# A change to a kernel

A Trainium2 kernel in raw Bass. Each change is traced through the code before it is run; then its result is given, and at the end why.

## The inputs

The reference program's inputs, by name, type and shape:

~~~text
L0_attn_x: float32 [8, 512, 128]
L0_attn_W_qkv: float32 [128, 384]
L0_ffn_gate_weight: float32 [32, 128]
L0_ffn_e_score_correction_bias: float32 [32]
L0_ffn_experts_gate_up: float32 [32, 128, 128]
L0_ffn_experts_down: float32 [32, 128, 64]
L0_ffn_shared_gate_w: float32 [128, 128]
L0_ffn_shared_up_w: float32 [128, 128]
L0_ffn_shared_down_w: float32 [128, 128]
L1_attn_q_w: float32 [128, 128]
L1_attn_q_b: float32 [128]
L1_attn_k_w: float32 [128, 128]
L1_attn_k_b: float32 [128]
L1_attn_v_w: float32 [128, 128]
L1_attn_v_b: float32 [128]
L1_attn_o_w: float32 [128, 128]
L1_attn_o_b: float32 [128]
L1_attn_qn_scale: float32 [128]
L1_attn_kn_scale: float32 [128]
L1_ffn_w_gate: int32 [384, 128]
L1_ffn_w_up: int32 [384, 128]
L1_ffn_w_down: int32 [128, 384]
~~~

## The kernel

This version passes the check below. Parts that the changes do not touch are left out, as marked.

~~~python
from contextlib import ExitStack
import concourse.bass as bass
from concourse import mybir
F32 = mybir.dt.float32
F32R = mybir.dt.float32r
BF16 = mybir.dt.bfloat16
U32 = mybir.dt.uint32
I32 = mybir.dt.int32
ALU = mybir.AluOpType
ACT = mybir.ActivationFunctionType
AX = mybir.AxisListType
P = 128
NB = 8
T = 512
NT = T // P
H = 16
HD = P // H
HG = 4
NG = H // HG
CT = P // HG
PARTS = 3
PAIRS = 6
QKR = PAIRS * HD
MXR = QKR + PARTS
HALF = P // 2
UN = 2
NU = NG * NT * (HG // UN)
PSLOTS = 4
NE = NG * NT
E = 32
EI = 64
NPAIR = E // 2
FF = NPAIR + 1
TOPG, TOPK, NGRP = 4, 6, 8
ROUTE_SCALE = 2.5
HID = 384
NH3 = HID // P
LN_EPS = 1e-5
RMS_EPS = 1e-8
RENORM_EPS = 1e-8
WEIGHT_SCALE = 1.0 / 127.0
S1_N = H * NT
FB = 3
LATE = 8
HH = H // 2
V_AT, Q_AT, K_AT = 16, 24, 34
MT_AT = (48, 11)
OT_AT = (29, 46, 62, 9)
STATS_AT, NORM_AT = 16, 21
LOOP_U = 12
LOOP_U1 = 16
V1_AT, RMS_AT, SCALE_AT = 2, 16, 19
FRONT_AT = (18, 20, 22, 24, 26, 28)
TURN_AT, ALL_AT, PROJECT_AT, NORM1_AT, X_AT = 4, 6, 8, 10, 15
ATT1_SHAPES = {"w": [P, 6, P], "bqk": [P, 4], "norm_scale": [P, 2], "vb": [P, P], "ob": [P, P], "cos": [P, T],
               "sin": [P, T]}
GUEST_AT = {"v": V_AT, "q": Q_AT, "k": K_AT, "max0": MT_AT[0], "max1": MT_AT[1],
            "o0": OT_AT[0], "o1": OT_AT[1], "o2": OT_AT[2], "o3": OT_AT[3]}
TURNS = [t for n in range(S1_N) for t in [g for g, at in GUEST_AT.items() if at == n] + [n]]
BANK = {t: i % FB for i, t in enumerate(TURNS)}
def exists(turn, b):
    if not isinstance(b, int):
        return True
    if isinstance(turn, int):
        first, last = (1, NB) if turn < LATE else (0, NB - 1)
    else:
        first, last = {"q": (0, NB - 2), "k": (0, NB - 2), "v": (0, NB - 1), "max0": (0, NB - 1),
                       "o3": (2, NB)}.get(turn, (1, NB))
    return first <= b <= last
def score_of(turn, b):
    return (b, turn + S1_N - LATE) if turn < LATE else (b + 1, turn - LATE)
def turn_before(turn, b):
    order = TURNS[:TURNS.index(turn)]
    for back in range(2):
        for t in reversed(order):
            if BANK[t] == BANK[turn] and exists(t, b - back):
                return t, back
        order = TURNS
    return None
def turns_of(u, second):
    return [t for n in s1_range(u, second) for t in TURNS if t == n or GUEST_AT.get(t) == n]
def s1_range(u, second):
    at = lambda k: -(-S1_N * k // (2 * NU))
    return range(at(2 * u + second), at(2 * u + second + 1))
def layernorm_buffers(ctx, nc, name):
    def sb(n, shape):
        return ctx.enter_context(nc.sbuf_tensor(f"{name}_{n}", shape, F32))
    def sem(n):
        return ctx.enter_context(nc.semaphore(f"{name}_{n}"))
    return {"st": sb("st", [P, NT, 6]), "mv": sb("mv", [P, NT, 2]), "ve": sb("ve", [P, NT]),
            "rstd": sb("rstd", [P, NT]), "gate": sb("gate", [P, 1]),
            "dve": sem("ln_dve"), "pool": sem("ln_pool"), "x_done": sem("x_done")}
def layernorm_stats(nc, dve, ln, b, y):
    for k in range(NT):
        nc.vector.bn_stats(ln["st"][:, k, :], y[:, k, :]).then_inc(ln["dve"], 1)
    dve.wait_ge(ln["dve"], 2 * NT * b + NT)
    nc.vector.memset(ln["gate"][:, :], 0.0)
    for k in range(NT):
        nc.vector.bn_aggr(ln["mv"][:, k, :], ln["st"][:, k, :]).then_inc(ln["dve"], 1)
def layernorm_apply(nc, dve, g, ln, b, y):
    X = g["X"]
    dve.wait_ge(ln["pool"], 2 * b + 2)
    for k in range(NT):
        ins = nc.vector.tensor_scalar(X[:, b, k, :], y[:, k, :], ln["mv"][:, k, 0:1], ln["rstd"][:, k:k + 1],
                                      ALU.subtract, ALU.mult)
    ins.then_inc(ln["x_done"], 1)
def layernorm_pool(nc, pool, g, ln, b):
    pool.wait_ge(ln["dve"], 2 * NT * (b + 1))
    nc.gpsimd.tensor_tensor(ln["ve"][:, :], ln["mv"][:, :, 1], g["eps"][:, :], ALU.add).then_inc(ln["pool"], 1)
    pool.wait_ge(ln["pool"], 2 * b + 1)
    nc.gpsimd.tensor_tensor(ln["rstd"][:, :], ln["ve"][:, :], g["neg_half"][:, :], ALU.pow).then_inc(ln["pool"], 1)
def s1_place(n):
    return 2 * (n // (2 * NT)) + n % 2, n // 2 % NT
def stack_rows(tile, h, n_rows):
    return tile[HALF * (h % 2):HALF * (h % 2) + n_rows, h // 2, :]
def write_pairs(sp, scratch, parts, n, done):
    dst = scratch.rearrange("r p t -> p r t")
    for k in range(2):
        src = parts[:, n, 0:2, :] if n == 0 else parts[:, n, 1 + k:2 + k, :].broadcast_to([P, 2, T])
        sp.dma_start(dst[:, 2 * k:2 * k + 2, :], src).then_inc(done, 16)
    sp.dma_start(dst[:, 4:6, :], parts[:, n, 0:3:2, :]).then_inc(done, 16)
def read_pairs(sp, scratch, dst, grp, done):
    for i in range(2):
        src = bass.AP(tensor=scratch.tensor, offset=(i * HH + 2 * grp) * T, ap=[[H * T, QKR], [1, 2 * T]])
        sp.dma_start(dst[HALF * i:HALF * i + QKR, 2 * grp:2 * grp + 2, :], src).then_inc(done, 16)
def split_in_parts(eng, ops, src, rest, parts, k, split, parts_done, zero=None):
    first, last = (0, 2) if k % 2 == 0 else (2, 0)
    def copy(dst, a):
        if zero is None:
            return ops.tensor_copy(dst, a)
        return ops.tensor_tensor(dst, a, zero, ALU.add)
    copy(parts[:, first, :], src).then_inc(split, 1)
    eng.wait_ge(split, 3 * k + 1)
    ops.tensor_tensor(rest, src, parts[:, first, :], ALU.subtract).then_inc(split, 1)
    eng.wait_ge(split, 3 * k + 2)
    copy(parts[:, 1, :], rest).then_inc(split, 1)
    eng.wait_ge(split, 3 * k + 3)
    ops.tensor_tensor(parts[:, last, :], rest, parts[:, 1, :], ALU.subtract).then_inc(parts_done, 1)
def walk(eng, units, loop_u=LOOP_U, qk_first=False):
    if qk_first:
        units(-2, 0, 0, NU, True, False, False, False)
    units(-1, 1, 0, NU, True, True, False, False)
    units(0, 0, 0, loop_u, False, True, True, False)
    with eng.Fori(0, (NB - 2) // 2) as i:
        for q in range(2):
            units(2 * i + q, q, loop_u, NU, True, True, True, False)
            units(2 * i + q + 1, 1 - q, 0, loop_u, False, True, True, True)
    units(NB - 2, 0, loop_u, NU, False, True, True, False)
    units(NB - 1, 1, 0, loop_u, False, False, True, True)
    units(NB - 1, 1, loop_u, NU, False, False, True, False)
def attention0(nc, g, x_t, w_qkv, load_more, more_in):
    X, ident = g["X"], g["ident"]
    scratch = [[nc.dram_tensor(f"parts_{n}{i}", [PAIRS, P, T], BF16).ap() for i in range(2)] for n in "qk"]
    with ExitStack() as ctx:
        def sb(name, shape, dt=F32):
            return ctx.enter_context(nc.sbuf_tensor("a0_" + name, shape, dt))
        def sem(name):
            return ctx.enter_context(nc.semaphore("a0_" + name))
        w = sb("w", [P, 3, P])
        xt = [sb(f"xt{i}", [P, T]) for i in range(2)]
        qk = sb("qk", [P, 2, T])
        rest = sb("rest", [P, 2, T])
        parts = sb("parts", [P, 2, PARTS, T], BF16)
        qs = [sb(f"qs{i}", [P, HH, T], BF16) for i in range(2)]
        ks = [sb(f"ks{i}", [P, HH, T], BF16) for i in range(2)]
        va = [sb(f"va{i}", [P, NT, H, CT]) for i in range(2)]
        prob = sb("prob", [P, PSLOTS, UN, T])
        osb = sb("osb", [P, 2, T])
        nmax = sb("nmax", [P, 2, 2, HH * NT // 2])
        mrest = sb("mrest", [P, 2, HH * NT // 2])
        msplit = sb("msplit", [P, 2, PARTS, HH * NT // 2], BF16)
        mparts = sb("mparts", [HH * NT * PARTS, P], BF16)
        identb = sb("identb", [P, P], BF16)
        rec = sb("rec", [P, NT, HG])
        att = sb("att", [P, NT, P])
        ln = layernorm_buffers(ctx, nc, "a0")
        ps_s = ctx.enter_context(nc.psum_tensor("a0_ps_s", [P, 2, UN, T], F32))
        ps_f = ctx.enter_context(nc.psum_tensor("a0_ps_f", [P, FB, T], F32))
        ps_o = ctx.enter_context(nc.psum_tensor("a0_ps_o", [P, T], F32))
        w_in, x_in, xt_in = sem("w_in"), g["x_in"], [sem(f"xt_in{i}") for i in range(2)]
        cleared = sem("cleared")
        q_done, k_done, v_done = sem("q_done"), sem("k_done"), sem("v_done")
        q_taken, k_taken, v_taken = sem("q_taken"), sem("k_taken"), sem("v_taken")
        split, parts_done = sem("split"), sem("parts_done")
        parts_out, fill_in, max_in = sem("parts_out"), sem("fill_in"), sem("max_in")
        stack_in = [sem(f"stack_in{i}") for i in range(NG)]
        s1_done, max_done = sem("s1_done"), sem("max_done")
        mt_done, mt_chain, mt_parts, mt_copied = (sem(f"mt_{n}") for n in ("done", "chain", "parts", "copied"))
        s2_done, exp_done, pv_done = sem("s2_done"), sem("exp_done"), sem("pv_done")
        o_taken, ot_done, rec_done, att_done, sum_done = (
            sem(n) for n in ("o_taken", "ot_done", "rec_done", "att_done", "sum_done"))
        S2_C, EXP_C, PV_C, O_C, OT_C, ATT_C = NU, 2, PSLOTS // 2, 1, 2, 1
        PARTS_C, OUT_C, MAX_C, MP_C = 2, 6 * 16, 2 * 16, 2
        def turned_max(half_no):
            return ps_f[0:HH * NT * PARTS, BANK[f"max{half_no}"], :].bitcast(BF16)[:, 0:P]
        block = ctx.enter_context(nc.Block())
        @block.sync
        def _(sp):
            def load_xt(b, p):
                sp.dma_start(xt[p][:, :], x_t[:, bass.ds(b * T, T)]).then_inc(xt_in[p], 16)
            def parts_to_dram(b, p):
                for n in range(2):
                    sp.wait_ge(parts_done, 2 * b + n + 1 + PARTS_C)
                    write_pairs(sp, scratch[n][p], parts, n, parts_out)
            def stack(b, p, grp, before=False):
                if before:
                    sp.wait_ge(s2_done, NU * (b - 2) + (grp + 1) * (NU // NG) + S2_C)
                for n, dst in ((0, qs), (1, ks)):
                    read_pairs(sp, scratch[n][p], dst[p], grp, stack_in[grp])
            def max_rows(b, p, half_no):
                sp.wait_ge(mt_copied, 2 * b + half_no + 1)
                for i in range(2):
                    sp.dma_start(qs[p][HALF * i + QKR:HALF * i + MXR, half_no * HH // 2:(half_no + 1) * HH // 2, :],
                                 mparts[i * PARTS * HH * NT // 2:(i + 1) * PARTS * HH * NT // 2, :]).then_inc(max_in, 16)
            def step(b, p, qk_on, front, back):
                if back:
                    max_rows(b, p, 1)
                if front and back:
                    stack(b + 1, 1 - p, NG - 1, True)
                if qk_on:
                    sp.wait_ge(v_done, b + 1)
                    load_xt(b + 2, p)
                    parts_to_dram(b + 2, p)
                if front:
                    max_rows(b + 1, 1 - p, 0)
                if qk_on:
                    sp.wait_ge(parts_out, OUT_C * (b + 3) + OUT_C)
                    for grp in range(NG - 1):
                        stack(b + 2, p, grp, True)
            load_xt(0, 0)
            sp.dma_start(w[:, :, :], w_qkv.rearrange("d (a c) -> d a c", a=3)).then_inc(w_in, 16)
            load_xt(1, 1)
            for i in range(2):
                for half in range(2):
                    src = bass.AP(tensor=g["fill"].tensor, offset=0, ap=[[0, PARTS], [1, HH * T]])
                    sp.dma_start(ks[i][HALF * half + QKR:HALF * half + MXR, :, :], src).then_inc(fill_in, 16)
            parts_to_dram(0, 0)
            sp.wait_ge(parts_out, OUT_C + OUT_C)
            for grp in range(NG):
                stack(0, 0, grp)
            sp.dma_start(X[:, :, :, :], g["x"].rearrange("b (k p) d -> p b k d", p=P)).then_inc(x_in, 16)
            parts_to_dram(1, 1)
            max_rows(0, 0, 0)
            sp.wait_ge(parts_out, 2 * OUT_C + OUT_C)
            for grp in range(NG - 1):
                stack(1, 1, grp)
            load_more(sp)
            with sp.Fori(0, (NB - 2) // 2) as i:
                step(2 * i, 0, True, True, True)
                step(2 * i + 1, 1, True, True, True)
            step(NB - 2, 0, False, True, True)
            step(NB - 1, 1, False, False, True)
            more_in(sp)
        @block.scalar
        def _(act):
            def take(dst, src, ready, value, done):
                act.wait_ge(ready, value)
                nc.scalar.activation(dst, src, ACT.Copy).then_inc(done, 1)
            def take_v(b, p):
                take(va[p][:, :, :, 0:HD],
                     ps_f[:, BANK["v"], :].rearrange("p (k h d) -> p k h d", k=NT, h=H), v_done, b + 1, v_taken)
            def take_qk(b, n):
                act.wait_ge(parts_done, 2 * b + n - 1 + PARTS_C)
                take(qk[:, n, :], ps_f[:, BANK["qk"[n]], :], (q_done, k_done)[n], b + 1, (q_taken, k_taken)[n])
            def take_o(b, grp):
                act.wait_ge(ot_done, NG * b + grp - 1 + OT_C)
                take(osb[:, grp % 2, :], ps_o[:, :], pv_done, NE * b + NT * (grp + 1) + PV_C, o_taken)
            def take_max(b, half_no):
                k = 2 * b + half_no
                act.wait_ge(max_in, MAX_C * k + MAX_C)
                take(mparts[:, :], turned_max(half_no), mt_done, k + 1, mt_copied)
            def units(b, p, u0, u1, qk_on, front, back, tail):
                for u in range(u0, u1):
                    if back:
                        act.wait_ge(s2_done, NU * b + u + 1 + S2_C)
                        if u % 2 == 0:
                            act.wait_ge(pv_done, NE * b + u // 2 - PSLOTS // 2 + 1 + PV_C)
                        nc.scalar.activation(prob[:, u % PSLOTS, :, :], ps_s[:, u % 2, :, :], ACT.Exp,
                                             scale=float(P) ** -0.5).then_inc(exp_done, 1)
                    for second in range(2):
                        if second and u % 8 == 1 and (back if u > 8 else tail):
                            take_o(*((b, u // 8 - 1) if u > 8 else (b - 1, NG - 1)))
                        for t in turns_of(u, second):
                            if front and t == "v":
                                take_v(b + 1, 1 - p)
                            if qk_on and t == "q":
                                take_qk(b + 2, 0)
                            if qk_on and t == "k":
                                take_qk(b + 2, 1)
                            if front and t == "max0":
                                take_max(b + 1, 0)
                            if back and t == "max1":
                                take_max(b, 1)
            act.sem_inc(exp_done, EXP_C)
            act.sem_inc(o_taken, O_C)
            act.wait_ge(cleared, 5)
            take_qk(0, 0)
            take_qk(0, 1)
            walk(act, units)
            take_o(NB - 1, NG - 1)
        @block.tensor
        def _(pe):
            pe.sem_inc(s2_done, S2_C)
            pe.sem_inc(pv_done, PV_C)
            pe.sem_inc(ot_done, OT_C)
            pe.wait_ge(w_in, 16)
            def turn_max(b, half_no):
                pe.wait_ge(mt_parts, 2 * b + half_no + 1 + MP_C)
                nc.tensor.transpose(turned_max(half_no), msplit[:, :, :, :], identb[:, :]).then_inc(mt_done, 1)
            def v_product(b, p):
                pe.wait_ge(xt_in[p], 8 * (b - p) + 16)
                for kt in range(NT):
                    mm = nc.tensor.matmul(ps_f[:, BANK["v"], kt * P:(kt + 1) * P], xt[p][:, kt * P:(kt + 1) * P],
                                          w[:, 2, :], start=True, stop=True)
                mm.then_inc(v_done, 1)
            def qk_product(b, p, n):
                pe.wait_ge(xt_in[p], 8 * (b - p) + 16)
                nc.tensor.matmul(ps_f[:, BANK["qk"[n]], :], w[:, n, :], xt[p][:, :], start=True,
                                 stop=True).then_inc((q_done, k_done)[n], 1)
            def s1(b, p, n, bank):
                h, qt = s1_place(n)
                if n % (S1_N // NG) == 0:
                    pe.wait_ge(stack_in[h // HG], 64 * (b + 1))
                nc.tensor.matmul(ps_f[:, bank, :], stack_rows(qs[p], h, QKR)[:, qt * P:(qt + 1) * P],
                                 stack_rows(ks[p], h, QKR), start=True, stop=True).then_inc(s1_done, 1)
            def free_bank(b, t):
                before = turn_before(t, b)
                if before is None:
                    return
                t, b = before[0], b - before[1]
                if isinstance(t, int):
                    pe.wait_ge(max_done, S1_N * b + t - LATE + 1)
                elif t in "qk":
                    pe.wait_ge(q_taken if t == "q" else k_taken, b + 2)
                elif t == "v":
                    pe.wait_ge(v_taken, b + 1)
                elif t in ("max0", "max1"):
                    pe.wait_ge(mt_copied, 2 * b + (t == "max0"))
                else:
                    pe.wait_ge(att_done, NG * (b - 1) + (int(t[1]) + 1) % NG + ATT_C)
            def take_turn(b, p, t, qk_on, front, back, tail):
                if isinstance(t, int):
                    if back if t < LATE else front:
                        free_bank(b, t)
                        score_b, n = score_of(t, b - 1)
                        s1(score_b, 1 - p if t < LATE else p, n, BANK[t])
                elif t == "v":
                    if front:
                        free_bank(b, t)
                        v_product(b, p)
                elif t in "qk":
                    if qk_on:
                        free_bank(b, t)
                        qk_product(b + 1, 1 - p, "qk".index(t))
# ... lines 355 to 369 left out
            def s2(b, p, u):
                grp, kt, pair = u // (2 * NT), u // 2 % NT, u % 2
                if u in (0, NU // 2):
                    pe.wait_ge(max_in, MAX_C * (2 * b + u // (NU // 2) + 1) + MAX_C)
                pe.wait_ge(exp_done, NU * b + u - 1 + EXP_C)
                for i in range(UN):
                    h = grp * HG + pair * UN + i
                    mm = nc.tensor.matmul(ps_s[:, u % 2, i, :], stack_rows(ks[p], h, MXR)[:, kt * P:(kt + 1) * P],
                                          stack_rows(qs[p], h, MXR), start=True, stop=True)
                mm.then_inc(s2_done, 1)
            def pv(b, p, e):
                grp, kt = e // NT, e % NT
                if e == 0:
                    pe.wait_ge(v_taken, b + 1)
                if kt == 0:
                    pe.wait_ge(o_taken, NG * b + grp + O_C)
                pe.wait_ge(exp_done, NU * b + 2 * e + 2 + EXP_C)
                for j in range(HG):
                    mm = nc.tensor.matmul(ps_o[j * CT:(j + 1) * CT, :], va[p][:, kt, grp * HG + j, :],
                                          prob[:, (2 * e + j // UN) % PSLOTS, j % UN, :],
                                          start=(kt == 0), stop=(kt == NT - 1))
                mm.then_inc(pv_done, 1)
            def turn_o(b, grp):
                pe.wait_ge(o_taken, NG * b + grp + 1 + O_C)
                for qt in range(NT):
                    mm = nc.tensor.transpose(ps_f[:, BANK[f"o{grp}"], qt * P:(qt + 1) * P],
                                             osb[:, grp % 2, qt * P:(qt + 1) * P], ident[:, :])
                mm.then_inc(ot_done, 1)
            def units(b, p, u0, u1, qk_on, front, back, tail):
                for u in range(u0, u1):
                    if back:
                        s2(b, p, u)
                    for second in range(2):
                        if second and u % 2 and (back if u > 1 else tail):
                            if u > 1:
                                pv(b, p, u // 2 - 1)
                            else:
                                pv(b - 1, 1 - p, NE - 1)
                        for t in turns_of(u, second):
                            take_turn(b + 1, 1 - p, t, qk_on, front, back, tail)
            qk_product(0, 0, 0)
            if BANK["q"] == BANK["k"]:
                pe.wait_ge(q_taken, 1)
            qk_product(0, 0, 1)
            pe.wait_ge(q_taken, 1)
            pe.wait_ge(k_taken, 1)
            pe.wait_ge(g["consts_in"], 16)
            pe.wait_ge(cleared, 5)
            pe.wait_ge(fill_in, 4 * 16)
            walk(pe, units)
            pv(NB - 1, 1, NE - 1)
            pe.wait_ge(att_done, NG * NB - 1 + ATT_C)
            turn_o(NB - 1, NG - 1)
        @block.vector
        def _(dve):
            dve.sem_inc(max_in, MAX_C)
            dve.sem_inc(att_done, ATT_C)
            dve.wait_ge(g["consts_in"], 16)
            nc.vector.tensor_copy(identb[:, :], ident[:, :]).then_inc(cleared, 1)
            for i in range(2):
                nc.vector.memset(va[i][:, :, :, HD + 1:CT], 0.0).then_inc(cleared, 1)
                nc.vector.memset(va[i][:, :, :, HD:HD + 1], 1.0).then_inc(cleared, 1)
            def reduce_max(b, n, bank):
                h, qt = s1_place(n)
                half_no, col = h // HH, h % HH // 2 * NT + qt
                if n % (S1_N // 2) == 0:
                    dve.wait_ge(mt_parts, 2 * b + half_no - 1 + MP_C)
                dve.wait_ge(s1_done, S1_N * b + n + 1)
                nc.vector.tensor_reduce(nmax[:, half_no, h % 2, col:col + 1], ps_f[:, bank, :], AX.X, ALU.max,
                                        negate=True).then_inc(max_done, 1)
            def divide(b, grp):
                o = ps_f[:, BANK[f"o{grp}"], :].rearrange("p (k j c) -> p k j c", k=NT, c=CT)
                dve.wait_ge(ot_done, NG * b + grp + 1 + OT_C)
                dve.wait_ge(att_done, NG * b + grp + ATT_C)
                nc.vector.reciprocal(rec[:, :, :], o[:, :, :, HD]).then_inc(rec_done, 1)
                dve.wait_ge(rec_done, NG * b + grp + 1)
                dst = att[:, :, grp * HG * HD:(grp + 1) * HG * HD].rearrange("p k (j c) -> p k j c", c=HD)
                nc.vector.tensor_tensor(dst, o[:, :, :, 0:HD],
                                        rec[:, :, :].unsqueeze(3).broadcast_to([P, NT, HG, HD]),
                                        ALU.mult).then_inc(att_done, 1)
            def stats(b):
                dve.wait_ge(sum_done, b + 1)
                layernorm_stats(nc, dve, ln, b, att)
            def units(b, p, u0, u1, qk_on, front, back, tail):
                for u in range(u0, u1):
                    for second in range(2):
                        for t in turns_of(u, second):
                            if back and t in ("o0", "o1", "o2"):
                                divide(b, int(t[1]))
                            if tail and t == "o3":
                                divide(b - 1, NG - 1)
                            if tail and t == STATS_AT:
                                stats(b - 1)
                            if tail and t == NORM_AT:
                                layernorm_apply(nc, dve, g, ln, b - 1, att)
                            if isinstance(t, int) and (back if t < LATE else front):
                                reduce_max(*score_of(t, b), BANK[t])
            for n in range(2):
                dve.wait_ge((q_taken, k_taken)[n], 1)
                split_in_parts(dve, nc.vector, qk[:, n, :], rest[:, n, :], parts[:, n, :, :], n, split, parts_done)
            walk(dve, units)
            divide(NB - 1, NG - 1)
            stats(NB - 1)
            layernorm_apply(nc, dve, g, ln, NB - 1, att)
        @block.gpsimd
        def _(pool):
            pool.sem_inc(parts_done, PARTS_C)
            pool.sem_inc(parts_out, OUT_C)
            pool.sem_inc(mt_parts, MP_C)
            def split_max(b, half_no):
                k = 2 * b + half_no
                src = nmax[:, half_no, :, :]
                zero = g["zero"][:, :].unsqueeze(2).broadcast_to(list(mrest.shape))
                pool.wait_ge(mt_done, k)
                pool.wait_ge(max_done, S1_N * b + S1_N // 2 * (half_no + 1))
                nc.gpsimd.tensor_tensor(msplit[:, :, 0, :], src, zero, ALU.add).then_inc(mt_chain, 1)
                pool.wait_ge(mt_chain, 3 * k + 1)
                nc.gpsimd.tensor_tensor(mrest[:, :, :], src, msplit[:, :, 0, :], ALU.subtract).then_inc(mt_chain, 1)
                pool.wait_ge(mt_chain, 3 * k + 2)
                nc.gpsimd.tensor_tensor(msplit[:, :, 1, :], mrest[:, :, :], zero, ALU.add).then_inc(mt_chain, 1)
                pool.wait_ge(mt_chain, 3 * k + 3)
                nc.gpsimd.tensor_tensor(msplit[:, :, 2, :], mrest[:, :, :], msplit[:, :, 1, :],
                                        ALU.subtract).then_inc(mt_parts, 1)
            def add_x(b):
                pool.wait_ge(att_done, NG * (b + 1) + ATT_C)
                nc.gpsimd.tensor_tensor(att[:, :, :], att[:, :, :], X[:, b, :, :], ALU.add).then_inc(sum_done, 1)
            def split_qk(b, n):
                pool.wait_ge(parts_out, OUT_C * b + OUT_C)
                pool.wait_ge((q_taken, k_taken)[n], b + 1)
                split_in_parts(pool, nc.gpsimd, qk[:, n, :], rest[:, n, :], parts[:, n, :, :], 2 * b + n, split,
                               parts_done, g["zero"][:, :].broadcast_to([P, T]))
            def units(b, p, u0, u1, qk_on, front, back, tail):
                if u0 == 0 and back:
                    split_max(b, 1)
                if u0 == 0 and tail:
                    add_x(b - 1)
                    layernorm_pool(nc, pool, g, ln, b - 1)
                if u1 == NU and qk_on:
                    split_qk(b + 2, 0)
                    split_qk(b + 2, 1)
                if u1 == NU and front:
                    split_max(b + 1, 0)
            pool.wait_ge(x_in, 16)
            walk(pool, units)
            add_x(NB - 1)
            layernorm_pool(nc, pool, g, ln, NB - 1)
def attention1(nc, g, c, xh, xl, ff):
    X, ident = g["X"], g["ident"]
    scratch = [[nc.dram_tensor(f"parts1_{n}{i}", [PAIRS, P, T], BF16).ap() for i in range(2)] for n in "qk"]
    with ExitStack() as ctx:
        def sb(name, shape, dt=F32):
            return ctx.enter_context(nc.sbuf_tensor("a1_" + name, shape, dt))
        def sem(name):
            return ctx.enter_context(nc.semaphore("a1_" + name))
        w, bqk, norm_scale, vb, ob, cos, sin = (c[n] for n in ATT1_SHAPES)
        xb = sb("xb", [P, NT, P])
        xn = xb
        xr = sb("xr", [P, NT, P])
        ms = sb("ms", [P, NT])
        rr = sb("rr", [P, NT])
        xrh, xrl = sb("xrh", [P, T], F32R), sb("xrl", [P, T], F32R)
        wh, wl = sb("wh", [P, 4, P], F32R), sb("wl", [P, 4, P], F32R)
        turned = sb("turned", [P, 2, T])
        att_t = sb("att_t", [P, T])
        xt = [sb(f"xt{i}", [P, T]) for i in range(2)]
        qk = sb("qk", [P, 2, T])
        rest = sb("rest", [P, T])
        parts = sb("parts", [P, 2, PARTS, T], BF16)
        qs = [sb(f"qs{i}", [P, HH, T], BF16) for i in range(2)]
        ks = [sb(f"ks{i}", [P, HH, T], BF16) for i in range(2)]
        va = [sb(f"va{i}", [P, NT, H, CT]) for i in range(2)]
        prob = sb("prob", [P, PSLOTS, UN, T])
        osb = sb("osb", [P, 2, T])
        rec = sb("rec", [P, NT, HG])
        att = sb("att", [P, NT, P])
        ln = layernorm_buffers(ctx, nc, "a1")
        ps_s = ctx.enter_context(nc.psum_tensor("a1_ps_s", [P, 2, UN, T], F32))
        ps_f = ctx.enter_context(nc.psum_tensor("a1_ps_f", [P, 2, T], F32))
        ps_o = ctx.enter_context(nc.psum_tensor("a1_ps_o", [P, T], F32))
        ps_t = ctx.enter_context(nc.psum_tensor("a1_ps_t", [P, NT, P], F32))
        w_scaled, cleared = sem("w_scaled"), sem("cleared")
        x_step, x_pow, xr_done = sem("x_step"), sem("x_pow"), sem("xr_done")
        xrh_done = sem("xrh_done")
        f_done, f_taken, rope_step, rope_done = sem("f_done"), sem("f_taken"), sem("rope_step"), sem("rope_done")
        v_done, v_taken, split, parts_done = sem("v_done"), sem("v_taken"), sem("split"), sem("parts_done")
        parts_out, stack_in = sem("parts_out"), [[sem(f"stack_in{i}{j}") for j in range(NG)] for i in range(2)]
        at_done, at_taken, y_done, y_taken = sem("at_done"), sem("at_taken"), sem("y_done"), sem("y_taken")
        xn_done, x_turned, x_hi, x_parted = sem("xn_done"), sem("x_turned"), sem("x_hi"), sem("x_parted")
        s2_done, exp_done, pv_done = sem("s2_done"), sem("exp_done"), sem("pv_done")
        o_taken, ot_done, rec_done, att_done, sum_done = (
            sem(n) for n in ("o_taken", "ot_done", "rec_done", "att_done", "sum_done"))
        S2_C, EXP_C, PV_C, O_C, OT_C, ATT_C = NU, 2, PSLOTS // 2, 1, 2, 1
        PARTS_C, OUT_C = 2, 6 * 16
        FN = 6
        Y_C, R_C, XP_C = 1, 1, 1
        block = ctx.enter_context(nc.Block())
        @block.sync
        def _(sp):
            def parts_to_dram(b, p):
                for n in range(2):
                    sp.wait_ge(parts_done, 2 * b + n + 1 + PARTS_C)
                    write_pairs(sp, scratch[n][p], parts, n, parts_out)
            def stack(b, p):
                sp.wait_ge(parts_out, OUT_C * (b + 1) + OUT_C)
                for grp in range(NG):
                    for n, dst in ((0, qs), (1, ks)):
                        read_pairs(sp, scratch[n][p], dst[p], grp, stack_in[p][grp])
            def step(b, p, qk_on, front):
                if front:
                    sp.wait_ge(s2_done, NU * b + S2_C)
                    stack(b + 1, 1 - p)
                if qk_on:
                    parts_to_dram(b + 2, p)
            parts_to_dram(0, 0)
            stack(0, 0)
            for src, ints, _, _ in ff["weights"]:
                sp.dma_start(ints[:, :, :], src).then_inc(ff["in"], 16)
            parts_to_dram(1, 1)
            with sp.Fori(0, (NB - 2) // 2) as i:
                step(2 * i, 0, True, True)
                step(2 * i + 1, 1, True, True)
            step(NB - 2, 0, False, True)
        @block.scalar
        def _(act):
            def take(dst, src, ready, value, done):
                act.wait_ge(ready, value)
                nc.scalar.activation(dst, src, ACT.Copy).then_inc(done, 1)
            def take_o(b, grp):
                act.wait_ge(ot_done, NG * b + grp - 1 + OT_C)
                take(osb[:, grp % 2, :], ps_o[:, :], pv_done, NE * b + NT * (grp + 1) + PV_C, o_taken)
            def units(b, p, u0, u1, qk_on, front, back, tail):
                for u in range(u0, u1):
                    if back:
                        act.wait_ge(s2_done, NU * b + u + 1 + S2_C)
                        if u % 2 == 0:
                            act.wait_ge(pv_done, NE * b + u // 2 - PSLOTS // 2 + 1 + PV_C)
                        nc.scalar.activation(prob[:, u % PSLOTS, :, :], ps_s[:, u % 2, :, :], ACT.Sigmoid,
                                             scale=float(HD) ** -0.5).then_inc(exp_done, 1)
                    if u % 8 == 1 and (back if u > 8 else tail):
                        take_o(*((b, u // 8 - 1) if u > 8 else (b - 1, NG - 1)))
            act.sem_inc(exp_done, EXP_C)
            act.sem_inc(o_taken, O_C)
            walk(act, units, LOOP_U1, True)
            take_o(NB - 1, NG - 1)
        @block.tensor
        def _(pe):
            pe.sem_inc(s2_done, S2_C)
            pe.sem_inc(pv_done, PV_C)
            pe.sem_inc(ot_done, OT_C)
            pe.wait_ge(w_scaled, 4)
            def v_product(b, p):
                pe.wait_ge(f_taken, FN * (b + 1))
                for kt in range(NT):
                    mm = nc.tensor.matmul(ps_f[:, 1, kt * P:(kt + 1) * P], xt[p][:, kt * P:(kt + 1) * P],
                                          w[:, 4, :], start=True, stop=True)
                mm.then_inc(v_done, 1)
            def front_use(b, p, k, v_too):
                if k == 0:
                    pe.wait_ge(x_step, 4 * b + 1)
                elif k == 1:
                    pe.wait_ge(xr_done, b + 1)
                    if v_too:
                        pe.wait_ge(v_taken, b)
                if k >= 2:
                    pe.wait_ge(f_taken, FN * b + max(k - 1, 2))
                if k < 2:
                    src = (xb, xr)[k]
                    for kt in range(NT):
# ... lines 638 to 677 left out
            def turn_all(b):
                pe.wait_ge(att_done, NG * (b + 1) + ATT_C)
                for kt in range(NT):
                    mm = nc.tensor.transpose(ps_t[:, kt, :], att[:, kt, :], ident[:, :])
                mm.then_inc(at_done, 1)
            def project(b):
                pe.wait_ge(at_taken, b + 1)
                for kt in range(NT):
                    mm = nc.tensor.matmul(ps_t[:, kt, :], att_t[:, kt * P:(kt + 1) * P], w[:, 5, :],
                                          start=True, stop=True)
                mm.then_inc(y_done, 1)
            def turn_x_next(b, held):
                pe.wait_ge(xn_done, b + 1)
                pe.wait_ge(att_done, held)
                for kt in range(NT):
                    mm = nc.tensor.transpose(ps_t[:, kt, :], xn[:, kt, :], ident[:, :])
                mm.then_inc(x_turned, 1)
            def units(b, p, u0, u1, qk_on, front, back, tail):
                for u in range(u0, u1):
                    if front and u == V1_AT:
                        v_product(b + 1, 1 - p)
                    if back:
                        s2(b, p, u)
                    if u % 2 == 1 and (back if u > 1 else tail):
                        pv(*((b, p, u // 2 - 1) if u > 1 else (b - 1, 1 - p, NE - 1)))
                    if u % 8 == TURN_AT and (back if u > 8 else tail):
                        turn_o(*((b, u // 8 - 1) if u > 8 else (b - 1, NG - 1)))
                    if u == ALL_AT and tail:
                        turn_all(b - 1)
                    if u == PROJECT_AT and tail:
                        project(b - 1)
                    if u == X_AT and tail:
                        turn_x_next(b - 1, NG * b + 1 + ATT_C)
                    if u in FRONT_AT and qk_on:
                        front_use(b + 2, p, FRONT_AT.index(u), front)
            walk(pe, units, LOOP_U1, True)
# ... lines 714 to 720 left out
        def _(dve):
# ... lines 722 to 741 left out
            def scale_x(b):
                dve.wait_ge(x_pow, b + 1)
                nc.vector.tensor_tensor(xr[:, :, :], xb[:, :, :],
                                        rr[:, :].unsqueeze(2).broadcast_to([P, NT, P]), ALU.mult).then_inc(xr_done, 1)
# ... lines 746 to 765 left out
            def take_v(b, p):
                if not isinstance(b, int) or b >= 2:
                    dve.wait_ge(pv_done, NE * (b - 1) + PV_C)
                dve.wait_ge(v_done, b + 1)
                nc.vector.tensor_tensor(va[p][:, :, :, 0:HD],
                                        ps_f[:, 1, :].rearrange("p (k h d) -> p k h d", k=NT, h=H),
                                        vb[:, :].rearrange("p (h d) -> p h d", h=H).unsqueeze(1).broadcast_to(
                                            [P, NT, H, HD]), ALU.add).then_inc(v_taken, 1)
# ... lines 774 to 784 left out
            def take_all(b):
                dve.wait_ge(at_done, b + 1)
                nc.vector.tensor_copy(att_t[:, :], ps_t[:, :, :]).then_inc(at_taken, 1)
            def add_x(b):
                dve.wait_ge(y_done, b + 1)
                nc.vector.tensor_tensor(att[:, :, :], ps_t[:, :, :],
                                        ob[:, :].unsqueeze(1).broadcast_to([P, NT, P]), ALU.add).then_inc(y_taken, 1)
                dve.wait_ge(y_taken, b + 1 + Y_C)
                nc.vector.tensor_tensor(att[:, :, :], att[:, :, :], X[:, b, :, :], ALU.add).then_inc(sum_done, 1)
                dve.wait_ge(sum_done, b + 1)
                layernorm_stats(nc, dve, ln, b, att)
            def split_first(n):
                dve.wait_ge(rope_done, n + 1 + R_C)
                split_in_parts(dve, nc.vector, qk[:, n, :], rest[:, :], parts[:, n, :, :], n, split, parts_done)
            def norm(b):
                layernorm_apply(nc, dve, g, ln, b, att)
                dve.wait_ge(ln["x_done"], b + 1)
                nc.vector.memset(ln["gate"][:, :], 0.0)
                nc.vector.tensor_copy(xn[:, :, :], X[:, b, :, :]).then_inc(xn_done, 1)
            def part_x(b):
                src = ps_t[:, :, :].rearrange("p k d -> p (k d)")
                dve.wait_ge(x_turned, b + 1)
                nc.vector.memset(ln["gate"][:, :], 0.0)
                nc.vector.tensor_copy(xh[:, b, :], src).then_inc(x_hi, 1)
                dve.wait_ge(x_hi, b + 1)
                nc.vector.tensor_tensor(xl[:, b, :], src, xh[:, b, :], ALU.subtract).then_inc(x_parted, 1)
            def units(b, p, u0, u1, qk_on, front, back, tail):
                if isinstance(b, int) and b == 0 and u0 == 0:
                    dve.wait_ge(rope_done, 4 + R_C)
                    prepare_ffn_weights(nc, dve, ff, turned[:, 0, 0:HID].rearrange("p (n d) -> p n d", n=NH3))
                for u in range(u0, u1):
                    if front and u == V1_AT:
                        take_v(b + 1, 1 - p)
                    if u % 8 == TURN_AT and (back if u > 8 else tail):
                        divide(*((b, u // 8 - 1) if u > 8 else (b - 1, NG - 1)))
                    if u == ALL_AT and tail:
                        take_all(b - 1)
                    if u == PROJECT_AT and tail:
                        add_x(b - 1)
                    if u == NORM1_AT and tail:
                        norm(b - 1)
                    if u == X_AT and tail:
                        part_x(b - 1)
                    if u == RMS_AT and qk_on:
                        rms(b + 2)
                    if u == SCALE_AT and qk_on:
                        scale_x(b + 2)
                    if u in FRONT_AT and qk_on:
                        take_front(b + 2, p, FRONT_AT.index(u))
                        if isinstance(b, int) and b == -2 and u in FRONT_AT[3::2]:
                            split_first(FRONT_AT.index(u) // 2 - 1)
                if isinstance(b, int) and b == -2:
                    dve.wait_ge(cleared, 4)
# ... lines 838 to 844 left out
        def _(pool):
            pool.sem_inc(parts_done, PARTS_C)
            pool.sem_inc(parts_out, OUT_C)
            def split_qk(b, n):
                pool.wait_ge(parts_out, OUT_C * b + OUT_C)
                pool.wait_ge(rope_done, 2 * b + n + 1 + R_C)
                split_in_parts(pool, nc.gpsimd, qk[:, n, :], rest[:, :], parts[:, n, :, :], 2 * b + n, split,
                               parts_done, g["zero"][:, :].broadcast_to([P, T]))
            def units(b, p, u0, u1, qk_on, front, back, tail):
                if u0 == 0 and tail:
                    layernorm_pool(nc, pool, g, ln, b - 1)
                if u1 == NU and qk_on:
                    pool.wait_ge(x_step, 4 * (b + 3))
                    nc.gpsimd.tensor_tensor(rr[:, :], ms[:, :], g["neg_half"][:, :], ALU.pow).then_inc(x_pow, 1)
                    if isinstance(b, int) and b == -2:
                        for i in range(2):
                            nc.gpsimd.memset(va[i][:, :, :, HD + 1:CT], 0.0).then_inc(cleared, 1)
                            nc.gpsimd.memset(va[i][:, :, :, HD:HD + 1], 1.0).then_inc(cleared, 1)
                    else:
                        split_qk(b + 2, 0)
                        split_qk(b + 2, 1)
            walk(pool, units, LOOP_U1, True)
            layernorm_pool(nc, pool, g, ln, NB - 1)
def shared(ctx, nc, x, ident_in, fill):
    def sb(name, shape):
        return ctx.enter_context(nc.sbuf_tensor("g_" + name, shape, F32))
    def sem(name):
        return ctx.enter_context(nc.semaphore(name))
# ... lines 873 to 878 left out
        def _(sp):
            sp.dma_start(g["ident"][:, :], g["ident_in"]).then_inc(g["consts_in"], 16)
        @block.gpsimd
        def _(pool):
            nc.gpsimd.memset(g["eps"][:, :], LN_EPS).then_inc(g["consts"], 1)
            nc.gpsimd.memset(g["neg_half"][:, :], -0.5).then_inc(g["consts"], 1)
            nc.gpsimd.memset(g["zero"][:, :], 0.0).then_inc(g["consts"], 1)
            pool.wait_ge(g["consts"], 3)
def turn_x_and_route(nc, g, r, ctx, xh, xl, weights, gate):
    X, exp_logits = g["X"], g["exp_logits"]
    xt = ctx.enter_context(nc.sbuf_tensor("moe_xt", [P, NB, T], F32))
    ps = ctx.enter_context(nc.psum_tensor("moe_ps_x", [P, 2, T], F32))
    ps_l0 = ctx.enter_context(nc.psum_tensor("moe_ps_l0", [P, T], F32))
    ps_l = ctx.enter_context(nc.psum_tensor("moe_ps_l", [P, 2 * T // E, E], F32))
    turned, copied, x_hi, w_hi, parted, logits, exp_done = (
        ctx.enter_context(nc.semaphore("moe_" + n))
        for n in ("turned", "copied", "x_hi", "w_hi", "parted", "logits", "exp_done"))
    W_POOL, X_POOL = (1, 2), range(5)
# ... lines 897 to 914 left out
            def weight_hi(n):
                nc.scalar.activation(weights[n][1][:, :, :], weights[n][0][:, :, :], ACT.Copy).then_inc(w_hi, 1)
            def x_part(b):
                act.wait_ge(copied, b + 1)
                nc.scalar.activation(xh[:, b, :], xt[:, b, :], ACT.Copy).then_inc(x_hi, 1)
# ... lines 920 to 957 left out
def router_buffers(ctx, nc, g):
    def sb(name, shape, dt=F32):
        return ctx.enter_context(nc.sbuf_tensor("r_" + name, shape, dt))
# ... lines 961 to 967 left out
    r["vec"] = ctx.enter_context(nc.semaphore("r_vec"))
    return r
STEPS = 25
STEPS_BEHIND = (4, 6, 8, 8, 8, 10, 10, 12, 13, 14, 15, 18, 22, STEPS)
# ... lines 972 to 975 left out
    def largest(values):
        for t in range(NT):
            ins = v.max(r["top"][:, t, :], values[:, t, :])
        return ins
    def places(values):
        for t in range(NT):
            ins = v.max_index(r["topi"][:, t, :], r["top"][:, t, :], values[:, t, :])
        return ins
    def hits(n, width):
        shape = [P, NT, n, width]
        return v.tensor_tensor(r["hit"][:, :, 0:n, 0:width], r["topf"][:, :, 0:n].unsqueeze(3).broadcast_to(shape),
                               g["iota"][:, 0:width].unsqueeze(1).unsqueeze(1).broadcast_to(shape), ALU.is_equal)
    def any_hit(dst, n, width):
        return v.tensor_reduce(dst, r["hit"][:, :, 0:n, 0:width].rearrange("p t k e -> p t e k"), AX.X, ALU.add)
# ... lines 990 to 1042 left out
def feed_forward(nc, g, name, n_un, xh, xl, wg, wu, wd, routed=None, out=None):
    with ExitStack() as ctx:
        def sb(n, shape, dt=F32):
            return ctx.enter_context(nc.sbuf_tensor(f"{name}_{n}", shape, dt))
        def sem(n):
            return ctx.enter_context(nc.semaphore(f"{name}_{n}"))
        X = g["X"]
        LAG = 3
        END = n_un + LAG
        CT_TURN, CT_COPY = 15, 16
        RG = 2 if routed else 3
        RH = min(4, n_un)
# ... lines 1055 to 1063 left out
        ps = ctx.enter_context(nc.psum_tensor(f"{name}_ps", [P, 8, T], F32))
# ... lines 1065 to 1074 left out
        C = 6
        def place(j, ring):
            even = n_un - n_un % ring
            return j % ring if j < even else ring + j - even
        def since(j, place_of, limit=n_un):
            same = [q for q in range(limit) if place_of(q) == place_of(j)]
            before = [j - q for q in same if q < j]
            return min(before or [n_un + j - q for q in same])
# ... lines 1083 to 1085 left out
        def at(b, j, delay=0):
            back, j = -((j - delay) // n_un), (j - delay) % n_un
            if isinstance(b, int) and not 0 <= b - back < NB:
                return None
            return b - back, j
        def end_of(b, j, delay=0):
            unit = at(b, j, END + delay)
            return unit[0] if unit is not None and unit[1] == 0 else None
# ... lines 1094 to 1103 left out
        def routes(b):
            return routed and not (isinstance(b, int) and b + 1 >= NB)
# ... lines 1106 to 1108 left out
            def _(sp):
                rows = out.rearrange("b (k p) d -> p b k d", p=P)
                with sp.Fori(0, NB) as b:
                    sp.wait_ge(ln["x_done"], b + 2)
                    sp.dma_start(rows[:, bass.ds(b, 1), :, :], X[:, bass.ds(b, 1), :, :]).then_inc(g["x_out"], 16)
                sp.wait_ge(g["x_out"], 16 * NB)
# ... lines 1115 to 1117 left out
            def product(dst, w, x_parts, j):
                hi, lo = x_parts
                nc.tensor.matmul(dst, w[0][:, j, :], hi, start=True, stop=False)
                nc.tensor.matmul(dst, w[1][:, j, :], hi, start=False, stop=False)
                return nc.tensor.matmul(dst, w[0][:, j, :], lo, start=False, stop=True)
# ... lines 1123 to 1154 left out
            def turn_ct(b):
                pe.wait_ge(r["vec"], STEPS * (b + 1))
                if not isinstance(b, int) or b >= 2:
                    pe.wait_ge(t_taken, b - 1 + C)
                for k in range(NT):
                    mm = nc.tensor.transpose(ps_ct[:, k * P:(k + 1) * P], r["cpart"][:, k, :, :], r["identb"][:, :])
                mm.then_inc(ct_turned, 1)
            def step(b, j):
                if at(b, j) is not None:
                    unit(b, j)
                if at(b, j, LAG) is not None:
                    down(*at(b, j, LAG))
                if end_of(b, j) is not None:
                    turn(end_of(b, j))
                if j == CT_TURN and routes(b):
                    turn_ct(b + 1)
# ... lines 1171 to 1178 left out
            def silu(b, j):
                n = n_un * b + j
                act.wait_ge(g_done, n + 1)
                act.wait_ge(prod_done, n - since(j, bank) + 1 + C)
                nc.scalar.activation(gated[:, bank(j), :], ps_g[:, bank(j), :], ACT.Silu).then_inc(silu_done, 1)
            def hidden_hi(b, j):
                n = n_un * b + j
                act.wait_ge(hid_done, n + 1 + C)
                act.wait_ge(d_done, n - since(j, part_at) + 1 + C)
                nc.scalar.activation(hh[:, part_at(j), :], hid[:, hid_at(j), :], ACT.Copy).then_inc(hh_done, 1)
            def step(b, j):
                if end_of(b, j) is not None:
                    act.wait_ge(d_done, n_un * (end_of(b, j) + 1) + C)
                    nc.scalar.activation(dsb[:, :], ps_d, ACT.Copy).then_inc(d_taken, 1)
                if at(b, j) is not None:
                    silu(b, j)
                if at(b, j, 1) is not None:
                    hidden_hi(*at(b, j, 1))
# ... lines 1197 to 1220 left out
            def copy_ct(b):
                dve.wait_ge(ct_turned, b + 1)
                nc.vector.memset(r["carrier"][:, :], 0.0)
                nc.vector.tensor_copy(ct[:, b, :], ps_ct[:, 0:T]).then_inc(ct_taken, 1)
            def step(b, j):
                if at(b, j) is not None:
                    unit(b, j)
                if end_of(b, j, 3) is not None:
                    layernorm_apply(nc, dve, g, ln, end_of(b, j, 3), y)
                if end_of(b, j) is not None:
                    e = end_of(b, j)
                    dve.wait_ge(ln["x_done"], e + 1)
                    dve.wait_ge(t_done, e + 1)
                    nc.vector.tensor_tensor(y[:, :, :], ps_t.rearrange("p (k d) -> p k d", k=NT), X[:, e, :, :],
                                            ALU.add).then_inc(t_taken, 1)
                if end_of(b, j, 1) is not None:
                    dve.wait_ge(t_taken, end_of(b, j, 1) + 1 + C)
                    layernorm_stats(nc, dve, ln, end_of(b, j, 1), y)
                if routes(b):
                    if j < len(STEPS_BEHIND):
                        for k in range(STEPS_BEHIND[j - 1] if j else 0, STEPS_BEHIND[j]):
                            route_step(nc, dve, g, r, b + 1, k)
                    if j == CT_COPY:
                        copy_ct(b + 1)
# ... lines 1245 to 1250 left out
            def hidden_lo(b, j):
                n = n_un * b + j
                pool.wait_ge(hh_done, n + 1 + C)
                nc.gpsimd.tensor_tensor(hl[:, part_at(j), :], hid[:, hid_at(j), :], hh[:, part_at(j), :],
                                        ALU.subtract).then_inc(hl_done, 1)
            def step(b, j):
                if at(b, j, 1) is not None:
                    hidden_lo(*at(b, j, 1))
                if end_of(b, j, 2) is not None:
                    layernorm_pool(nc, pool, g, ln, end_of(b, j, 2))
# ... lines 1261 to 1274 left out
def program(nc, ident, fill, iota, sel, x, x_t, w_qkv, gate_t, bias, wg, wu, wd, w1, b1, v_b, o_b, qn, kn, cos, sin,
            fg, fu, fd, out):
    with ExitStack() as ctx:
        g = shared(ctx, nc, x, ident, fill)
        c1 = {n: ctx.enter_context(nc.sbuf_tensor("a1_" + n, shape, F32)) for n, shape in ATT1_SHAPES.items()}
        c1_in = ctx.enter_context(nc.semaphore("a1_in"))
        setup(nc, g)
        with ExitStack() as part:
            def sb(name, shape, dt=F32, ctx=part):
                return ctx.enter_context(nc.sbuf_tensor(name, shape, dt))
# ... lines 1285 to 1288 left out
            moe_in = part.enter_context(nc.semaphore("moe_in"))
            def load_moe(sp):
                for dst, src in zip(raw + [sel_sb], (wg, wu, wd, sel)):
                    sp.dma_start(dst[:, :, :], src).then_inc(moe_in, 16)
                sp.dma_start(gate_sb[:, :], gate_t).then_inc(moe_in, 16)
                for dst, src in ((g["bias"], bias), (g["iota"], iota)):
                    sp.dma_start(dst[:, :], bass.AP(tensor=src.tensor, offset=0,
                                                    ap=[[0, P], [1, E]])).then_inc(moe_in, 16)
            def load_attention1(sp):
                for dst, src in ((c1["w"][:, :, :], w1), (c1["bqk"][:, :], b1), (c1["cos"][:, :], cos),
                                 (c1["sin"][:, :], sin), (c1["norm_scale"][:, 0:1], qn),
                                 (c1["norm_scale"][:, 1:2], kn),
                                 (c1["vb"][:, :], bass.AP(tensor=v_b.tensor, offset=0, ap=[[0, P], [1, P]])),
                                 (c1["ob"][:, :], bass.AP(tensor=o_b.tensor, offset=0, ap=[[0, P], [1, P]]))):
                    sp.dma_start(dst, src).then_inc(c1_in, 16)
            def load_more(sp):
                load_moe(sp)
                load_attention1(sp)
            def all_in(sp):
                sp.wait_ge(moe_in, 7 * 16)
                sp.wait_ge(c1_in, 8 * 16)
# ... lines 1310 to 1319 left out
        with ExitStack() as part:
            def sb(name, shape, dt=F32):
                return part.enter_context(nc.sbuf_tensor(name, shape, dt))
            shape = [P, NH3, P]
            ff = {"in": part.enter_context(nc.semaphore("ff_in")), "done": part.enter_context(nc.semaphore("ff_done")),
# ... lines 1325 to 1374 left out
def kernel(**inputs):
# ... lines 1376 to 1380 left out
    for name, a in layouts(inputs).items():
        arrays[f"in_{name}"] = a
        args.append(nc.dram_tensor(f"in_{name}", a.shape, _mybir.dt.from_np(a.dtype), kind="ExternalInput").ap())
    out = nc.dram_tensor("out_x", (NB, T, P), F32, kind="ExternalOutput").ap()
# ... lines 1385 to 1388 left out
~~~

## The check

Each version is built for the chip and then run in the instruction-level simulator with its race detector on. The run must end, and the outputs must be finite and agree with the reference within bounds. A version can fail by a data race, a semaphore race, a deadlock, NaN or inf, wrong values, a read of memory that it has not written, or a refusal by the build. The simulator fills memory that was never written with NaN and refuses most reads of bytes that still belong to an earlier tile. The race detector takes semaphore waits and drains, with what follows from them, as order. Queue order serves between TensorE's matmuls and transposes, except in the row-tile case below; on another engine it does not order a compute instruction's write after an earlier compute instruction's read, whatever the distance. It also counts as data races, when nothing orders them, two engines on one PSUM bank and 32-partition quadrant, reads included; two matmuls from different row tiles of one tiling mode into one bank and quadrant; and two Pool instructions in which different Q7 cores both read or both write the same 16 partitions, the cores being counted from each operand's start partition. A wait on an engine's compute instruction covers its earlier compute instructions. Most reads of SBUF or PSUM bytes last written under another tensor's name are refused, padding included.

## Change 1, to the kernel above

~~~diff
--- before.py
+++ after.py
@@ -41,10 +41,10 @@
 WEIGHT_SCALE = 1.0 / 127.0
 S1_N = H * NT
 FB = 3
-LATE = 8
+LATE = 20
 HH = H // 2
 V_AT, Q_AT, K_AT = 16, 24, 34
-MT_AT = (48, 11)
+MT_AT = (57, 25)
 OT_AT = (29, 46, 62, 9)
 STATS_AT, NORM_AT = 16, 21
 LOOP_U = 12
@@ -213,13 +213,14 @@
                     sp.dma_start(qs[p][HALF * i + QKR:HALF * i + MXR, half_no * HH // 2:(half_no + 1) * HH // 2, :],
                                  mparts[i * PARTS * HH * NT // 2:(i + 1) * PARTS * HH * NT // 2, :]).then_inc(max_in, 16)
             def step(b, p, qk_on, front, back):
+                if qk_on:
+                    sp.wait_ge(v_done, b + 1)
+                    load_xt(b + 2, p)
                 if back:
                     max_rows(b, p, 1)
                 if front and back:
                     stack(b + 1, 1 - p, NG - 1, True)
                 if qk_on:
-                    sp.wait_ge(v_done, b + 1)
-                    load_xt(b + 2, p)
                     parts_to_dram(b + 2, p)
                 if front:
                     max_rows(b + 1, 1 - p, 0)
~~~

### Trace

1. Hunks in order.
- `LATE` 8→20: changes `score_of`, `exists`, `free_bank`'s `max_done` target, and which turns run under `back` or `front` on PE and DVE.
- `MT_AT` (48,11)→(57,25): moves the turns `max0` and `max1`, and so the `BANK` rotation over `ps_f`'s three banks.
- `step` on sync: the `v_done` wait and `load_xt(b + 2, p)` move ahead of `max_rows(b, p, 1)` and the group 3 `stack`. This touches `xt`, `xt_in` and `max_in`.

2. Turn arithmetic. NU = 4·4·2 = 32 and S1_N = 64, so `s1_range(u, second)` holds the single turn 2u+second. Turns 20..63 of unit pass b give scores 0..43 of b+1. Turns 0..19 of pass b give scores 44..63 of b. Half 0 (scores 0..31) ends at turn 51, before `max0` at 57. Half 1 ends at turn 19, before `max1` at 25. With LOOP_U = 12 the first section covers turns 0..23, and `max1` moves into the second, which still has back=True and the same b.

3. Does `free_bank` still name the right counts? For an integer turn it waits `max_done >= S1_N*b + t - LATE + 1` with PE's b shifted by one. Turn 19 in pass 0 (PE b=1) gives 64+19-20+1 = 64, the count after score 63 of batch 0. Turn 20 in pass -1 (PE b=0) gives 1. `BANK` and `turn_before` are computed from the same lists. For `max1` the target is 2b in PE's b, so 2 after pass 0, as needed. The formulas follow the constants. `take_turn`'s tail is partly left out.

4. Are the stacks still protected? Group 2 of batch b+1 is now waited on at score 32, turn 52 (u=26), while `stack(b+2, 2)` needs only s2 unit 23 of b. Could the later DMAs fill the count of `stack_in[2]`? Sync first executes `max_rows(b + 1, 1 - p, 0)`, which waits for `mt_copied` from turn 57, behind turn 52's wait on PE. Group 3's wait, at turn 4 of the next pass, precedes `max1` at turn 25, which gates the next group 3 `stack`. Both are closed.

5. The sync move. Turn 24 in pass b runs `qk_product(b+2)`, which waits for `xt_in`, and `max_rows(b, p, 1)` needs turn 25. Loading xt first avoids that circular wait. The overwrite waits `v_done >= b+1`, so batch b's V product, issued after its q and k products, has read `xt[p]`. PE matmuls complete in order, as the Trainium skill's TensorE page says. Closed.

6. `nmax` reuse: score 0 at turn 20 waits `mt_parts >= 2b+1`, and score 32 at turn 52 waits `>= 2b+2`. These are the previous batch's halves, already split. `mparts` reuse is held by `max_in`. `s2` at u=16 needs the half 1 rows; `max1` is at u=12, ahead of it.

7. Pool against DVE in the first section. Pool `units` with u0 == 0 runs `split_max(b, 1)` first, then `add_x(b - 1)` and `layernorm_pool`. `split_max(b,1)` waits `max_done >= S1_N*b + 64`, which is now reached only by `reduce_max` at turn 19. DVE, in turn order, at t == STATS_AT = 16 runs `stats(b - 1)`, whose first line is `dve.wait_ge(sum_done, b)` in terms of the pass's b. Who raises `sum_done`? Only Pool's `add_x`.

8. With numbers. Pass -1 has no back or tail. Pass 0 has tail=False, so DVE skips `stats` and `max_done` reaches 64 at turn 19; `split_max(0,1)` passes. The loop's first trip runs `units(1, 1, 0, 12, True, True, True, True)`. DVE has reduced scores 0..59 of batch 1 by the end of turn 15, so `max_done` = 64+60 = 124. At turn 16 it waits `sum_done >= 1`. Pool stands in `split_max(1, 1)` waiting `max_done >= 128`, and `add_x(0)`, which would give `sum_done` = 1, is behind it. Neither queue can move. With LATE = 8 the last late score was at turn 7, before turn 16, which broke the cycle.

9. Can anything else raise these? `max_done` has no constant credit and is raised only by `reduce_max`; `sum_done` is likewise uncredited. The cycle is independent of timing.

10. Ranking: steps 3 to 6 expose no earlier race in passes -1 and 0. The Pool/DVE cycle in pass 1 at turn 16 is certain on every schedule, so the expected result is a hang.

Verdict before the run: it deadlocks (chance of passing: 3 in 100).

### Result

The version deadlocked.

~~~text
DeadlockException: Deadlock detected!
simulate(): machine quiescent with 12 timeline(s) still parked — deadlock:
  Core 0: DVE waits for PL, PL waits for DVE.
  The program has branches, so an instruction said to be still to come may never run.
  Core 0: DVE is stuck at I-3393 (BNStats, kernel.py:95): a0_sum_done (Sem141) is 0 and must be >= 1. PL I-4168 (TensorTensor, kernel.py:496) would add 1, but comes 9 instructions after I-4148, where PL is stuck; 3 more instructions would add to it.
  Core 0: PL is stuck at I-4148 (TensorTensor, kernel.py:486): a0_max_done (Sem129) is 124 and must be >= 128. DVE I-3132 (TensorReduce, kernel.py:439) adds 1 on each pass of its loop, and DVE is stuck in that loop at I-3393; 187 more instructions would add to it.
  Core 0: ACT is stuck at I-630 (EventSemaphore, just be
~~~

## Trying a fix

Steps 7 and 8 found this fault: DVE's `a0_sum_done` at 0 of 1 and Pool's `a0_max_done` at 124 of 128 are their two waits. Swapping Pool's calls cures it and keeps `LATE = 20`; moving `STATS_AT` past turn 19 would also serve, but closer to `NORM_AT`.

~~~diff
--- before.py
+++ after.py
@@ -501,9 +501,9 @@
                                parts_done, g["zero"][:, :].broadcast_to([P, T]))
             def units(b, p, u0, u1, qk_on, front, back, tail):
-                if u0 == 0 and back:
-                    split_max(b, 1)
                 if u0 == 0 and tail:
                     add_x(b - 1)
                     layernorm_pool(nc, pool, g, ln, b - 1)
+                if u0 == 0 and back:
+                    split_max(b, 1)
                 if u1 == NU and qk_on:
                     split_qk(b + 2, 0)
~~~

Pool now follows DVE's order: `divide` at turn 9 feeds `add_x`, `stats` at turn 16 feeds `layernorm_pool`, and the last late score at turn 19 feeds `split_max(b, 1)`, before `max1` at turn 25. No count changes, and `mt_done` still guards `msplit`. The remaining risk is a fault in later passes that the hang hid, in the moved banks or the left-out PE lines; the printed counts show none. Chance of passing: 87 in 100.

The patched version passed the check.

The run confirms that the swap ends the cycle in every pass and exposes no second fault; the patched version was not run on a chip. It cures the fault: Pool's order now follows the order in which DVE supplies its counts. All of the change stays. Where `tail` is set, `split_max(b, 1)` cannot start before DVE has passed the statistics anyway. `STATS_AT = 20` is another place, untried.

## Why change 1 failed

The deciding rule comes from the code and the message: an engine held at a wait does not reach its later increments until that wait is met. With `LATE = 8` the last late score fell at turn 7, ahead of the statistics, which protected the same Pool order.

A chip would hang too, since these semaphore waits cannot be met; the Trainium skill's hang page names an unsatisfiable set of waits as a cause.

The trace in hindsight. Steps 7 and 8 decided it: the message confirms their waits and their values. One detail of step 8 is false: `walk` calls that section as `units(1, 1, 0, 12, False, True, True, True)`, so `qk_on` is False there, not True. The cycle does not depend on it, since DVE's `units` does not read `qk_on` and Pool's reads it only where `u1 == NU`. The first run left untested most of what steps 3 to 6 close for later batches, because it stopped in pass 1. The patched version keeps `LATE`, `MT_AT` and the moved `load_xt`, and it passed, which supports those closings in the simulator. Step 6 gives the `mt_parts` targets without the credit `MP_C` of 2, which the code adds to both sides. Step 3 rested partly on the left-out tail of `take_turn`, as it said.

To carry over. When a change moves work to later turns on one engine, compare the new turn of its last increment with every wait that engine meets earlier. Check whether the engine that supplies such a wait is itself queued behind the moved increment.
